# A change to a kernel

A Trainium2 kernel in raw Bass. Each change is traced through the code before it is run; then its result is given, and at the end why.

## The inputs

From the reference program:

~~~python
kernel_name = 'mk_adaln_attn_ffn_d1_seqx_r8_a2a8ef'
~~~

The reference program's inputs, by name, type and shape:

~~~text
x: float32 [64, 32, 512]
itok_B_0_15: int32 [64]
itok_B_2_6: int32 [64]
L0_cond_weights: float32 [16, 32, 32]
L0_attn_qkv_w: float32 [12288, 512]
L0_attn_out_w: float32 [512, 4096]
L0_attn_gate_w: float32 [4096, 512]
L0_attn_norm_w: float32 [4096]
L0_cond2_W_gate: float32 [1376, 512]
L0_cond2_W_up: float32 [1376, 512]
L0_cond2_W_down: float32 [512, 1376]
L0_cond2_A_gate: float32 [1, 16, 16, 512]
L0_cond2_B_gate: float32 [1, 16, 1376, 16]
L0_cond2_A_up: float32 [1, 16, 16, 512]
L0_cond2_B_up: float32 [1, 16, 1376, 16]
L0_cond2_A_down: float32 [1, 16, 16, 1376]
L0_cond2_B_down: float32 [1, 16, 512, 16]
L0_ffn_weight_real: float32 [512, 512]
L0_ffn_bias: float32 [512]
~~~

## The kernel

This version passes the check below. Parts that the changes do not touch are left out, as marked.

~~~python
from contextlib import ExitStack
import numpy as np
import concourse.bass as bass
from concourse import mybir
F32 = mybir.dt.float32
F32R = mybir.dt.float32r
I32 = mybir.dt.int32
U32 = mybir.dt.uint32
ALU = mybir.AluOpType
ACT = mybir.ActivationFunctionType
P = 128
BATCH, SEQ, HID = 64, 32, 512
TOK = BATCH * SEQ
KH = HID // P
NT = 512
NC = TOK // NT
TILES = TOK // P
TPC = NT // P
BPC = NT // SEQ
HEADS, D = 32, 128
CONDS, RANK = 16, 16
F = 1376
FC = -(-F // P)
EPS = 1e-5
HD = HEADS * D
UNITS = HEADS * NC
FUNITS = FC * NC
Q, K, G, O = range(4)
GB = P // RANK
GT = GB * SEQ
NG = TOK // GT
GPC = NT // GT
LAST = UNITS - NC
FW_AT = [0, HID, 2 * HID, 3 * HID]
FP = len(FW_AT) - 1
def wait(eng, sem, value):
    if not isinstance(value, int) or value > 0:
        eng.wait_ge(sem, value)
def ck(c):
    return slice(c * NT, (c + 1) * NT)
def col(n, w=P):
    return slice(n * w, (n + 1) * w)
def build(nc, x_tok, x_t, cond_idx, rank_idx, consts, eye, cond_w, head_w, v_w, misc, a_w,
          ffn_w, b_w, bdown_w, lin_n, lin_t, bias, out):
    with ExitStack() as ctx:
        def sem(name):
            return ctx.enter_context(nc.semaphore(name))
        def sb(name, shape, dt=F32, scope=ctx):
            return scope.enter_context(nc.sbuf_tensor(name, shape, dt))
        banks = [ctx.enter_context(nc.psum_tensor(f"bank{n}", [P, NT], F32)) for n in range(8)]
        bank_q, bank_k, bank_g, bank_v, bank_s, bank_o, bank_x0, bank_x1 = banks
        bank_out = [bank_x0, bank_x1]
        bank_rank = [bank_s, bank_g]
        bank_f = [bank_s, bank_o, bank_x0, bank_x1]
        bank_bd = [bank_v, bank_q]
        acc = sb("acc", [P, KH, TOK])
        hx_hi = sb("hx_hi", [P, KH, TOK], F32R)
        hx_lo = sb("hx_lo", [P, KH, TOK], F32R)
        sq_acc = sb("sq_acc", [P, TOK])
        const = sb("const", [P, 2 + GB])
        cidx = sb("cidx", [P, TILES], I32)
        ridx = sb("ridx", [P, NG], I32)
        fidx = sb("fidx", [P, 2, NG], U32)
        fstep = sb("fstep", [P, NG], U32)
        aidx = sb("aidx", [P, NG], U32)
        ones = sb("ones", [P, P])
        ident = sb("ident", [P, P])
        bias_sb = sb("bias_sb", [P, KH])
        alpha = sb("alpha", [P, KH])
        att = ExitStack()
        v_hi = sb("v_hi", [P, KH, 2 * D], F32R, att)
        v_lo = sb("v_lo", [P, KH, 2 * D], F32R, att)
        raw_v = sb("raw_v", [P, KH, 2 * D], F32, att)
        raw = sb("raw", [P, 4, HID], F32, att)
        w_hi, w_lo = [None, None], [None, None]
        w_hi[0] = sb("w_hi0", [P, 4, HID], F32R, att)
        w_lo[0] = sb("w_lo0", [P, 4, HID], F32R, att)
        mixw = sb("mixw", [P, TILES, P], F32, att)
        gath = sb("gath", [P, TILES, SEQ], F32, att)
# ... lines 80 to 105 left out
        td = sb("td", [P, TOK])
        bdg = [sb(f"bdg{n}", [P, GPC, HID]) for n in range(2)]
# ... lines 108 to 114 left out
                fa_hi = sb("fa_hi", [P, NT], F32R, ffn)
                fa_lo = sb("fa_lo", [P, NT], F32R, ffn)
# ... lines 117 to 120 left out
        la_lo = sb("la_lo", [P, 2, GPC * P], F32R, ffn)
        sg = sq_acc[:, 0:NT]
        ft = sq_acc[:, NT:2 * NT]
        ffn.close()
        lin_stage = ExitStack()
        lin_tt = sb("lin_tt", [P, KH, HID], F32, lin_stage)
        lin_stage.close()
        sgn = sb("sgn", [P, KH, HID], F32R)
        bdg.append(sb("bdg2", [P, GPC, HID]))
        res = sb("res", [P, 4, NT])
        y_lo = rk_lo[:, :, :].rearrange("p a (o n) -> p a o n", o=KH)
        y_hi = rk_hi[:, :, :].rearrange("p a (o n) -> p a o n", o=KH)
        lin_rows = [fraw[:, col(k, HID)] for k in range(KH - 1)] + [sq_acc[:, 2 * NT:2 * NT + HID]]
        ld_small, ones_set, ld_late = sem("ld_small"), sem("ones_set"), sem("ld_late")
        ld_gath = [sem(f"ld_gath{c}") for c in range(NC)]
# ... lines 136 to 140 left out
        mix_done, mix_hi, mix_lo = sem("mix_done"), sem("mix_hi"), sem("mix_lo")
        acc_zero = sem("acc_zero")
        wh_done, wl_done, vh_done, vl_done = sem("wh_done"), sem("wl_done"), sem("vh_done"), sem("vl_done")
        q_done, k_done, g_done, v_done = sem("q_done"), sem("k_done"), sem("g_done"), sem("v_done")
        s_done, o_done, out_done = sem("s_done"), sem("o_done"), sem("out_done")
        q_sil, k_sil, v_sil, g_tanh, sq_done = sem("q_sil"), sem("k_sil"), sem("v_sil"), sem("g_tanh"), sem("sq_done")
        s_masked, t1_done, goh_done, go_done = sem("s_masked"), sem("t1_done"), sem("goh_done"), sem("go_done")
        sq_added, out_acc = sem("sq_added"), sem("out_acc")
        ld_xt = [sem(f"ld_xt{c}") for c in range(NC)]
        ld_ag = [sem(f"ld_ag{n}") for n in range(4)]
        ridx_done, rk_hi_done, rk_lo_done = sem("ridx_done"), sem("rk_hi_done"), sem("rk_lo_done")
        fidx_done, fidx_seen, at_done, at_copied = sem("fidx_done"), sem("fidx_seen"), sem("at_done"), sem("at_copied")
        ss_done, ms_done, rec_done, rstd_done = sem("ss_done"), sem("ms_done"), sem("rec_done"), sem("rstd_done")
        nrm_done, x1_done, x1_hi, x1_lo = sem("nrm_done"), sem("x1_done"), sem("x1_hi"), sem("x1_lo")
        rank_done, rank_masked, facc_zero = sem("rank_done"), sem("rank_masked"), sem("facc_zero")
        ld_f = [sem(f"ld_f{p}") for p in range(FP)]
        ld_lw = [sem(f"ld_lw{p}") for p in range(2)]
        lbh_done, lbl_done, lah_done, lal_done = sem("lbh_done"), sem("lbl_done"), sem("lah_done"), sem("lal_done")
        la_done, td_done, td_acc = sem("la_done"), sem("td_done"), sem("td_acc")
        fh_done, fl_done = sem("fh_done"), sem("fl_done")
        fg_done, fu_done, fo_done = sem("fg_done"), sem("fu_done"), sem("fo_done")
        fg_sil, fact_done, fah_done, fal_done, f_acc = sem("fg_sil"), sem("fact_done"), sem("fah_done"), sem("fal_done"), sem("f_acc")
        ld_bd = [sem(f"ld_bd{n}") for n in range(3)]
        ld_ln, ld_lt, sgn_done, alpha_done = sem("ld_ln"), sem("ld_lt"), sem("sgn_done"), sem("alpha_done")
        td_masked, bd_done, y_done, yh_done, yl_done = sem("td_masked"), sem("bd_done"), sem("y_done"), sem("yh_done"), sem("yl_done")
        lin_done, res_act, res_a, res_done = sem("lin_done"), sem("res_act"), sem("res_a"), sem("res_done")
        stored = [sem(f"stored{r}") for r in range(4)]
        def bank_mix(n):
            return banks[n] if n < KH else [bank_o, bank_x0, bank_x1][(n - KH) % 3]
        x_tiles = acc[:, :, :].rearrange("p k (a n) -> p (k a) n", n=HID)
        def three(pe, dst, w_h, w_l, x_h, x_l, first, last):
            pe.matmul(dst, w_h, x_h, start=first, stop=False)
            pe.matmul(dst, w_h, x_l, start=False, stop=False)
            return pe.matmul(dst, w_l, x_h, start=False, stop=last)
        block = ctx.enter_context(nc.Block())
        @block.sync
        def _(sp):
            sp.dma_start(cidx[:, :], cond_idx).then_inc(ld_small, 16)
            sp.dma_start(const[:, :], consts).then_inc(ld_small, 16)
            def load_x(c):
                at = slice(c * TPC, (c + 1) * TPC)
                sp.dma_start(x_tiles[:, at, :], x_tok[:, at, :]).then_inc(ld_x[c], 16)
            load_x(0)
            sp.wait_ge(ld_gath[0], 16 * TPC)
            sp.dma_start(raw_v[:, :, :], v_w[0]).then_inc(ld_v, 16)
            for p in range(4):
                sp.dma_start(raw[:, p, :], head_w[0, p]).then_inc(ld_w[p], 16)
            load_x(1)
            load_x(2)
            load_x(3)
            sp.dma_start(ridx[:, :], rank_idx).then_inc(ld_late, 16)
            sp.dma_start(bias_sb[:, :], bias).then_inc(ld_late, 16)
            sp.dma_start(ident[:, :], eye).then_inc(ld_late, 16)
            def load_head(n):
                for p in range(4):
                    sp.wait_ge(wl_done, 4 * n + p - 3)
                    sp.dma_start(raw[:, p, :], head_w[bass.ds(n, 1), p].rearrange("a p n -> p (a n)")
                                 ).then_inc(ld_w[p], 16)
            load_head(1)
            with sp.Fori(1, HEADS // 2) as m:
                sp.wait_ge(vl_done, 2 * m)
                sp.dma_start(raw_v[:, :, :], v_w[bass.ds(m, 1)].rearrange("a p k n -> p (a k) n")
                             ).then_inc(ld_v, 16)
                load_head(2 * m)
                load_head(2 * m + 1)
            sp.wait_ge(out_acc, 4 * LAST)
            for c in range(NC):
                if c == NC - 1:
                    sp.wait_ge(out_acc, 4 * UNITS)
                sp.dma_start(x_at[c], x_t[:, c, :]).then_inc(ld_xt[c], 16)
            for p in range(FP):
                sp.dma_start(fraw[:, FW_AT[p]:FW_AT[p + 1]], ffn_w[0, :, FW_AT[p]:FW_AT[p + 1]]
                             ).then_inc(ld_f[p], 16)
            with sp.Fori(1, FC) as f:
                for p in range(FP):
                    sp.wait_ge(fl_done, FP * f + p - FP + 1)
                    sp.dma_start(fraw[:, FW_AT[p]:FW_AT[p + 1]],
                                 ffn_w[bass.ds(f, 1), :, FW_AT[p]:FW_AT[p + 1]].rearrange("a p n -> p (a n)")
                                 ).then_inc(ld_f[p], 16)
            sp.wait_ge(fl_done, FP * FC)
            for o in range(KH):
                sp.dma_start(lin_rows[o], lin_n[o]).then_inc(ld_ln, 16)
            sp.wait_ge(fo_done, KH * (FUNITS - NC))
            sp.dma_start(lin_tt[:, :, :], lin_t).then_inc(ld_lt, 16)
            for n in range(NC * KH):
                c, o = n // KH, n % KH
                sp.wait_ge(res_done, n + 1)
                sp.dma_start(out[o, :, ck(c)], res[:, n % 4, :]).then_inc(stored[n % 4], 16)
            for r in range(4):
                sp.wait_ge(stored[r], 16 * NC * KH // 4)
        @block.gpsimd
        def _(pool):
# ... lines 233 to 239 left out
            def load_misc(n, par):
                pool.dma_start(mb[:, par, :], misc[bass.ds(n, 1)].rearrange("a p n -> p (a n)")
                               ).then_inc(ld_m[par], 16)
# ... lines 243 to 245 left out
            for c in range(NC):
                pool.memset(acc[:, :, ck(c)], 0.0).then_inc(acc_zero, 1)
            with pool.Fori(1, HEADS // 2) as m:
                for par in range(2):
                    pool.wait_ge(go_done, 8 * m - 4 + 4 * par)
                    load_misc(2 * m + par, par)
            def gather_a(g):
                if g >= 4:
                    pool.wait_ge(at_done, g - 3)
                pool.indirect_dma_start(ag[g % 4], None, a_w,
                                        bass.IndirectOffsetOnAxis(ap=aidx[:, g:g + 1], axis=0)
                                        ).then_inc(ld_ag[g % 4], 16)
            def gather_lora(slot, par, c):
                for g in range(GPC):
                    n = GPC * c + g
                    pool.indirect_dma_start(lraw[:, slot, g, :], None, b_w,
                                            bass.IndirectOffsetOnAxis(ap=fidx[:, par, n:n + 1], axis=0)
                                            ).then_inc(ld_lw[slot], 16)
            def gather_bdown(c):
                for g in range(GPC):
                    n = GPC * c + g
                    pool.indirect_dma_start(bdg[c % 3][:, g, :], None, bdown_w,
                                            bass.IndirectOffsetOnAxis(ap=aidx[:, n:n + 1], axis=0)
                                            ).then_inc(ld_bd[c % 3], 16)
            def split_x1(c):
                pool.wait_ge(x1_hi, c + 1)
                pool.tensor_tensor(hx_lo[:, :, ck(c)], acc[:, :, ck(c)], hx_hi[:, :, ck(c)].bitcast(F32),
                                   ALU.subtract).then_inc(x1_lo, 1)
            pool.wait_ge(ridx_done, 3)
            pool.wait_ge(out_acc, 4 * LAST)
# ... lines 276 to 288 left out
            for c in range(NC):
                pool.wait_ge(rank_done, GPC * (c + 1))
                pool.memset(acc[:, :, ck(c)], 0.0).then_inc(facc_zero, 1)
            pool.memset(td[:, :], 0.0).then_inc(facc_zero, 1)
            def next_lora(m, j):
                u, c, par, f = 8 * m + j, j % 4, j // 4 % 2, 2 * m + j // 4
                pool.wait_ge(lbl_done, u - 1)
                pool.wait_ge(la_done, u - 1)
                if c == 0 and not (isinstance(f, int) and f < 2):
                    pool.tensor_tensor(fidx[:, par, :], fidx[:, par, :], fstep[:, :], ALU.add
                                       ).then_inc(fidx_done, 1)
                    pool.wait_ge(fidx_done, f)
                pool.sem_inc(fidx_seen, 1)
                gather_lora(j % 2, par, c)
            pool.wait_ge(fidx_done, 1)
            for j in range(2, 8):
                next_lora(0, j)
            gather_bdown(0)
            gather_bdown(1)
            with pool.Fori(1, FUNITS // 8) as m:
                for j in range(8):
                    next_lora(m, j)
            for j in range(FUNITS % 8):
                next_lora(FUNITS // 8, j)
            pool.wait_ge(fo_done, KH * (FUNITS - NC))
            gather_bdown(2)
            pool.wait_ge(bd_done, KH)
            gather_bdown(3)
        @block.tensor
        def _(pe):
            def mix(c):
                pe.wait_ge(ld_x[c], 16)
                pe.wait_ge(mixw_done, 4 * (c + 1))
                for k in range(KH):
                    n = KH * c + k
                    if n > KH + 2:
                        pe.wait_ge(mix_lo, n - 2)
                    for t in range(TPC):
                        mm = pe.matmul(bank_mix(n)[:, col(t)], x_tiles[:, c * TPC + t, col(k)],
                                       mixw[:, c * TPC + t, :], start=True, stop=True)
                    mm.then_inc(mix_done, 1)
            def project(par, part, c, dst, done):
                for k in range(KH):
                    mm = three(pe, dst[:, :], w_hi[par][:, part, col(k)], w_lo[par][:, part, col(k)],
                               hx_hi[:, k, ck(c)], hx_lo[:, k, ck(c)], k == 0, k == KH - 1)
                mm.then_inc(done, 1)
            def project_v(c, half):
                for t in range(2 * half, 2 * half + 2):
                    at = col(c * TPC + t)
                    for k in range(KH):
                        mm = three(pe, bank_v[:, col(t % 2, 2 * D)], hx_hi[:, k, at], hx_lo[:, k, at],
                                   v_hi[:, k, :], v_lo[:, k, :], k == 0, k == KH - 1)
                mm.then_inc(v_done, 1)
            def attend(u, v, par, c):
                pe.wait_ge(s_masked, u + 1)
                pe.wait_ge(v_sil, 2 * v)
                wait(pe, t1_done, u)
                wait(pe, sq_done, u)
                for t in range(TPC):
                    mm = pe.matmul(bank_o[:, col(t)], vt[:, c * TPC + t, col(par)], sm[:, col(t)],
                                   start=True, stop=True)
                mm.then_inc(o_done, 1)
            def project_out(u, par, n):
                g = 4 * u + n
                if n == 0:
                    pe.wait_ge(go_done, u + 1)
                if not isinstance(g, int) or g > 1:
                    pe.wait_ge(out_acc, g - 1)
                three(pe, bank_out[n % 2][:, :], w_hi[par][:, O, col(n)], w_lo[par][:, O, col(n)],
                      go_hi[:, :], go_lo[:, :], True, True).then_inc(out_done, 1)
            def unit(i, j, mixing=False):
                u, c, par, h, m = 8 * i + j, j % 4, j // 4 % 2, 2 * i + j // 4, i + j // 8
                bc, bpar, bh, bm = (j - 1) % 4, (j - 1) // 4 % 2, 2 * i + (j - 1) // 4, i + (j - 1) // 8
                if par == 0:
                    if c == 0:
# ... lines 364 to 393 left out
                for t in range(TPC):
                    mm = pe.matmul(bank_s[:, col(t)], kt[:, col(t)], qt[:, col(t)], start=True, stop=True)
                mm.then_inc(s_done, 1)
                if j > 0:
                    project_out(u - 1, bpar, 2)
# ... lines 399 to 409 left out
            def sum_squares(c):
                pe.wait_ge(sq_added, LAST + c + 1)
                wait(pe, ms_done, c)
                pe.matmul(bank_v[:, :], ones[:, :], sq_acc[:, ck(c)], start=True, stop=True
                          ).then_inc(ss_done, 1)
# ... lines 415 to 419 left out
            def transpose_a(g):
                pe.wait_ge(ld_ag[g % 4], 16 * (g // 4) + 16)
                wait(pe, at_copied, 2 * g)
                for m in range(2):
                    for k in range(KH):
                        mm = pe.transpose(banks[m][:, col(k)], ag[g % 4][:, col(KH * m + k)], ident[:, :])
                mm.then_inc(at_done, 1)
            pe.wait_ge(q_sil, UNITS)
            pe.wait_ge(k_sil, UNITS)
# ... lines 429 to 433 left out
            for g in range(NG):
# ... lines 435 to 445 left out
                for m in range(2):
                    for k in range(KH):
                        mm = pe.matmul(bank_rank[g % 2][:, col(m, GT)], agt[:, g % 2, col(KH * m + k)],
                                       acc[:, k, col(g, GT)], start=(k == 0), stop=(k == KH - 1))
                mm.then_inc(rank_done, 1)
            def transpose_la(u, slot, chunk_loads):
                pe.wait_ge(ld_lw[slot], 16 * GPC * chunk_loads)
                wait(pe, lal_done, u)
                for g in range(GPC):
                    mm = pe.transpose(bank_v[:, col(g)], lraw[:, slot, g, col(2)], ident[:, :])
                mm.then_inc(la_done, 1)
            def up_or_gate(u, j, part, c, dst, done):
                par, slot = j // 4 % 2, j % 2
# ... lines 459 to 464 left out
                for g in range(GPC):
                    at = col(GPC * c + g, GT)
                    mm = three(pe, dst[:, col(g, GT)], lb_hi[:, slot, g, col(part)],
                               lb_lo[:, slot, g, col(part)], rk_hi[:, part, at], rk_lo[:, part, at],
                               False, g == GPC - 1)
                mm.then_inc(done, 1)
            def down_ranks(u, j):
                pe.wait_ge(fal_done, u + 1)
                pe.wait_ge(lal_done, u + 1)
                wait(pe, td_acc, u)
                for g in range(GPC):
                    mm = three(pe, bank_g[:, col(g, GT)], la_hi[:, j % 2, col(g)], la_lo[:, j % 2, col(g)],
                               fa_hi[:, col(g, GT)], fa_lo[:, col(g, GT)], True, True)
                mm.then_inc(td_done, 1)
            def funit(i, j, front=True):
                u, c, par, f = 8 * i + j, j % 4, j // 4 % 2, 2 * i + j // 4
                bpar, bf = (j - 1) // 4 % 2, 2 * i + (j - 1) // 4
                def downs():
                    for n in range(KH):
                        g = KH * (u - 1) + n
                        if n == 0 and (j - 1) % 4 == 0:
                            pe.wait_ge(fl_done, FP * bf + FP)
                        if not isinstance(g, int) or g > 3:
                            pe.wait_ge(f_acc, g - 3)
                        at = slice(FW_AT[2] + n * P, FW_AT[2] + (n + 1) * P)
                        three(pe, bank_f[n][:, :], fw_hi[bpar][:, at], fw_lo[bpar][:, at],
                              fa_hi[:, :], fa_lo[:, :], True, True).then_inc(fo_done, 1)
                if front:
                    if isinstance(i, int) and i == 0:
                        pe.wait_ge(x1_lo, c + 1)
                    if isinstance(i, int) and i == 0 and j < NC:
                        pe.wait_ge(rk_lo_done, c + 1)
                    if c == 0:
                        pe.wait_ge(fl_done, FP * f + 1)
                    wait(pe, fg_sil, u)
                    up_or_gate(u, j, 0, c, bank_q, fg_done)
                if j > 0:
                    down_ranks(u - 1, j - 1)
                    downs()
                if front:
                    if not (isinstance(i, int) and u == FUNITS - 1):
                        transpose_la(u + 1, (j + 1) % 2, 4 * i + (j + 1) // 2 + 1)
                    if c == 0:
                        pe.wait_ge(fl_done, FP * f + 2)
                    wait(pe, fact_done, u)
                    up_or_gate(u, j, 1, c, bank_k, fu_done)
            pe.wait_ge(ms_done, NC)
            transpose_la(0, 0, 1)
            funit(0, 0)
            pe.wait_ge(rank_masked, NG)
            funit(0, 1)
            pe.wait_ge(x1_lo, NC)
            pe.wait_ge(rk_lo_done, NC)
            with pe.Fori(0, FC // 2 - 1) as i:
                for j in range(2, 10):
                    funit(i, j)
            def bdown(c):
                pe.wait_ge(td_masked, c + 1)
                pe.wait_ge(ld_bd[c % 3], 16 * GPC * (c // 3 + 1))
                for o in range(KH):
                    n = KH * c + o
                    if n >= 2:
                        pe.wait_ge(y_done, n - 1)
                    for g in range(GPC):
                        mm = pe.matmul(bank_bd[n % 2][:, col(g, GT)], bdg[c % 3][:, g, col(o)],
                                       td[:, col(GPC * c + g, GT)], start=True, stop=True)
                    mm.then_inc(bd_done, 1)
            for j in range(2, 12):
                funit(FC // 2 - 1, j)
            pe.wait_ge(lal_done, FUNITS)
            pe.wait_ge(fg_sil, FUNITS)
            bdown(0)
            funit(FC // 2 - 1, 12, front=False)
            bdown(1)
            bdown(2)
            def linear(c):
                pe.wait_ge(yl_done, KH * (c + 1))
                for o in range(KH):
                    n = KH * c + o
                    if n >= 4:
                        pe.wait_ge(res_act, n - 3)
                    for k in range(KH):
                        pe.matmul(banks[4 + n % 4][:, :], sgn[:, k, col(o)], y_hi[:, c % 2, k, :],
                                  start=(k == 0), stop=False)
                        mm = pe.matmul(banks[4 + n % 4][:, :], sgn[:, k, col(o)], y_lo[:, c % 2, k, :],
                                       start=False, stop=(k == KH - 1))
                    mm.then_inc(lin_done, 1)
            bdown(NC - 1)
            pe.wait_ge(f_acc, KH * FUNITS)
            pe.wait_ge(sgn_done, KH)
            for c in range(NC):
                linear(c)
        @block.scalar
        def _(act):
            def head_hi(n, p, par):
                act.wait_ge(ld_w[p], 16 * n + 16)
                act.activation(w_hi[par][:, p, :], raw[:, p, :], ACT.Copy).then_inc(wh_done, 1)
            def v_hi_half(m, half):
                if half == 0:
                    act.wait_ge(ld_v, 16 * m + 16)
                at = slice(2 * half, 2 * half + 2)
                act.activation(v_hi[:, at, :], raw_v[:, at, :], ACT.Copy).then_inc(vh_done, 1)
            def mix_his(c, ks=range(KH)):
                for k in ks:
                    act.wait_ge(mix_done, KH * c + k + 1)
                    act.activation(hx_hi[:, k, ck(c)], bank_mix(KH * c + k)[:, :], ACT.Copy
                                   ).then_inc(mix_hi, 1)
            def silu_v(u_v, c, half):
                act.wait_ge(v_done, 2 * u_v + half + 1)
                act.activation(vt[:, c * TPC + 2 * half:c * TPC + 2 * half + 2, :],
                               bank_v[:, :].rearrange("p (t n) -> p t n", t=2), ACT.Silu).then_inc(v_sil, 1)
            def square(u):
                act.wait_ge(o_done, u + 1)
                wait(act, sq_added, u)
                act.activation(sq[:, :], bank_o[:, :], ACT.Square).then_inc(sq_done, 1)
            def unit(i, j, ahead=True, extra=None):
                u, c, par, h, m = 8 * i + j, j % 4, j // 4 % 2, 2 * i + j // 4, i + j // 8
                if par == 0:
                    silu_v(4 * m + c, c, 0)
                act.wait_ge(q_done, u + 1)
                act.activation(qt[:, :], bank_q[:, :], ACT.Silu).then_inc(q_sil, 1)
                if j > 0:
                    square(u - 1)
# ... lines 588 to 595 left out
                act.wait_ge(k_done, u + 1)
                act.activation(kt[:, :], bank_k[:, :], ACT.Silu).then_inc(k_sil, 1)
                act.wait_ge(g_done, u + 1)
                wait(act, t1_done, u)
                act.activation(tg[:, :], bank_g[:, :], ACT.Tanh, scale=0.5).then_inc(g_tanh, 1)
            mix_his(0, (0, 1))
            v_hi_half(0, 0)
# ... lines 603 to 614 left out
            def root(c):
                act.wait_ge(rec_done, c + 1)
                act.activation(sq_acc[:, ck(c)], sq_acc[:, ck(c)], ACT.Sqrt).then_inc(rstd_done, 1)
            def x1_his(c):
                act.wait_ge(x1_done, c + 1)
                act.activation(hx_hi[:, :, ck(c)], acc[:, :, ck(c)], ACT.Copy).then_inc(x1_hi, 1)
            def copy_at(g):
                act.wait_ge(at_done, g + 1)
                if g >= 2:
                    act.wait_ge(rank_done, g - 1)
                for m in range(2):
                    act.activation(agt[:, g % 2, col(m, HID)], banks[m][:, :], ACT.Copy
                                   ).then_inc(at_copied, 1)
            def between():
                root(1)
                x1_his(0)
# ... lines 631 to 646 left out
            def ffn_hi(f, p, par):
                act.wait_ge(ld_f[p], 16 * f + 16)
                at = slice(FW_AT[p], FW_AT[p + 1])
                act.activation(fw_hi[par][:, at], fraw[:, at], ACT.Copy).then_inc(fh_done, 1)
            def ranks_hi(c):
                act.wait_ge(rank_masked, GPC * (c + 1))
                act.activation(rk_hi[:, :, ck(c)], rk[:, :, ck(c)], ACT.Copy).then_inc(rk_hi_done, 1)
            def lora_hi(u, slot, slot_loads):
                act.wait_ge(ld_lw[slot], 16 * GPC * slot_loads)
                act.activation(lb_hi[:, slot, :, :], lraw[:, slot, :, 0:2 * P], ACT.Copy).then_inc(lbh_done, 1)
                act.wait_ge(la_done, u + 1)
                act.activation(la_hi[:, slot, :], bank_v[:, 0:GPC * P], ACT.Copy).then_inc(lah_done, 1)
            def funit(i, j, ahead=True):
                u, c, par, f = 8 * i + j, j % 4, j // 4 % 2, 2 * i + j // 4
                act.wait_ge(fg_done, u + 1)
                wait(act, fact_done, u)
                act.activation(sg, bank_q[:, :], ACT.Silu).then_inc(fg_sil, 1)
                if ahead and c < FP:
                    ffn_hi(f + 1, c, 1 - par)
                if isinstance(u, int) and u < 2:
                    for later in range(u + 1, 2 * u + 2):
                        ranks_hi(later)
                if not (isinstance(i, int) and u == FUNITS - 1):
                    lora_hi(u + 1, (j + 1) % 2, 4 * i + (j + 1) // 2 + 1)
                act.wait_ge(fact_done, u + 1)
                act.activation(fa_hi[:, :], ft, ACT.Copy).then_inc(fah_done, 1)
            act.wait_ge(x1_done, NC)
            act.wait_ge(at_done, NG)
            ranks_hi(0)
            ffn_hi(0, 0, 0)
            lora_hi(0, 0, 1)
            ffn_hi(0, 1, 0)
            ffn_hi(0, 2, 0)
            funit(0, 0)
            funit(0, 1)
            with act.Fori(0, FC // 2 - 1) as i:
                for j in range(2, 10):
                    funit(i, j)
            for j in range(2, 12):
                funit(FC // 2 - 1, j, ahead=j < 8)
                if j == 9:
                    act.wait_ge(ld_ln, 16 * KH)
                    for o in range(KH):
                        act.activation(lin_rows[o], lin_rows[o], ACT.Abs, scale=1.0 / HID,
                                       accum_out=alpha[:, o:o + 1]).then_inc(alpha_done, 1)
                if j == 11:
                    act.wait_ge(ld_lt, 16)
                    for k in range(KH):
                        act.activation(sgn[:, k, :], lin_tt[:, k, :], ACT.Sign).then_inc(sgn_done, 1)
            act.wait_ge(fo_done, KH * FUNITS)
            def y_his(c):
                for o in range(KH):
                    n = KH * c + o
                    act.wait_ge(y_done, n + 1)
                    if c >= 2 and o == 0:
                        act.wait_ge(lin_done, KH * (c - 1))
                    act.activation(y_hi[:, c % 2, o, :], acc[:, o, ck(c)], ACT.Copy).then_inc(yh_done, 1)
            y_his(0)
            for c in range(NC):
                if c + 1 < NC:
                    y_his(c + 1)
                if c == 0:
                    act.wait_ge(alpha_done, KH)
                for o in range(KH):
                    n = KH * c + o
                    act.wait_ge(lin_done, n + 1)
                    if n >= 4:
                        act.wait_ge(stored[n % 4], 16 * (n // 4))
                    act.activation(res[:, n % 4, :], banks[4 + n % 4][:, :], ACT.Identity,
                                   scale=alpha[:, o:o + 1], bias=bias_sb[:, o:o + 1]).then_inc(res_act, 1)
        @block.vector
        def _(dve):
            dve.wait_ge(ld_small, 32)
            dve.tensor_scalar(gidx[:, :], cidx[:, :], float(SEQ), const[:, 0:1], ALU.mult, ALU.add
                              ).then_inc(idx_done, 1)
            dve.memset(mixw[:, :, :], 0.0).then_inc(mixw_zero, 1)
            def head_lo(n, p, par):
                dve.wait_ge(wh_done, 4 * n + p + 1)
                dve.tensor_tensor(w_lo[par][:, p, :], raw[:, p, :], w_hi[par][:, p, :].bitcast(F32),
                                  ALU.subtract).then_inc(wl_done, 1)
            def v_lo_half(m, half):
                dve.wait_ge(vh_done, 2 * m + half + 1)
                at = slice(2 * half, 2 * half + 2)
                dve.tensor_tensor(v_lo[:, at, :], raw_v[:, at, :], v_hi[:, at, :].bitcast(F32),
                                  ALU.subtract).then_inc(vl_done, 1)
            def mixing_weights(c):
                ts = slice(c * TPC, (c + 1) * TPC)
                dve.wait_ge(ld_gath[c], 16 * TPC)
                for b in range(4):
                    rows = slice(SEQ * b, SEQ * (b + 1))
                    dve.tensor_copy(mixw[rows, ts, rows], gath[rows, ts, :]).then_inc(mixw_done, 1)
            def mix_los(c, ks=range(KH)):
                for k in ks:
                    dve.wait_ge(mix_hi, KH * c + k + 1)
                    dve.tensor_tensor(hx_lo[:, k, ck(c)], bank_mix(KH * c + k)[:, :],
                                      hx_hi[:, k, ck(c)].bitcast(F32), ALU.subtract).then_inc(mix_lo, 1)
            dve.wait_ge(mixw_zero, 1)
            mixing_weights(0)
# ... lines 745 to 753 left out
            def mask_s(u, par):
                dve.wait_ge(s_done, u + 1)
                dve.tensor_tensor(sm[:, :].rearrange("p (t n) -> p t n", t=TPC),
                                  bank_s[:, :].rearrange("p (t n) -> p t n", t=TPC),
                                  mb[:, par, 0:P].unsqueeze(1).to_broadcast([P, TPC, P]),
                                  ALU.mult).then_inc(s_masked, 1)
            def gate_o(u, par, c):
                dve.wait_ge(g_tanh, u + 1)
                dve.wait_ge(sq_done, u + 1)
                dve.scalar_tensor_tensor(out=t1[:, :], in0=tg[:, :], scalar=1.0, in1=bank_o[:, :],
                                         op0=ALU.add, op1=ALU.mult).then_inc(t1_done, 1)
                dve.wait_ge(t1_done, u + 1)
                dve.tensor_scalar(go_hi[:, :], t1[:, :], mb[:, par, P:P + 1], None, ALU.mult
# ... lines 767 to 773 left out
            def add_out(u, c, n):
                dve.wait_ge(out_done, 4 * u + n + 1)
                dve.tensor_tensor(acc[:, n, ck(c)], acc[:, n, ck(c)], bank_out[n % 2][:, :], ALU.add
                                  ).then_inc(out_acc, 1)
            def unit(i, j, ahead=True, extra=None):
                u, c, par, h, m = 8 * i + j, j % 4, j // 4 % 2, 2 * i + j // 4, i + j // 8
                bc, bpar = (j - 1) % 4, (j - 1) // 4 % 2
# ... lines 781 to 813 left out
            def mean(c):
                at = sq_acc[:, ck(c)]
                dve.wait_ge(ss_done, c + 1)
                dve.tensor_scalar(at, bank_v[:, :], 4.0 / HD, EPS, ALU.mult, ALU.add).then_inc(ms_done, 1)
                dve.wait_ge(ms_done, c + 1)
                dve.reciprocal(at, at).then_inc(rec_done, 1)
            def scale_o(c):
                at = acc[:, :, ck(c)]
                dve.wait_ge(rstd_done, c + 1)
                dve.tensor_tensor(at, at, sq_acc[:, ck(c)].unsqueeze(1).to_broadcast([P, KH, NT]),
                                  ALU.mult).then_inc(nrm_done, 1)
            def add_x(c):
                at = acc[:, :, ck(c)]
                dve.wait_ge(nrm_done, c + 1)
                dve.wait_ge(ld_xt[c], 16)
                dve.tensor_tensor(at, at, x_c[c], ALU.add).then_inc(x1_done, 1)
            def mask_ranks(g):
                dve.wait_ge(rank_done, g + 1)
                dve.tensor_tensor(rk[:, :, col(g, GT)].rearrange("p m (b s) -> p m b s", s=SEQ),
                                  bank_rank[g % 2][:, :].rearrange("p (m b s) -> p m b s", m=2, s=SEQ),
                                  const[:, 2:2 + GB].unsqueeze(1).unsqueeze(3).to_broadcast([P, 2, GB, SEQ]),
                                  ALU.mult).then_inc(rank_masked, 1)
            for j in range(2, 8):
                unit(HEADS // 2 - 1, j, ahead=j < 4,
                     extra={6: lambda: scale_o(0), 7: lambda: scale_o(1)}.get(j))
                if j in (6, 7):
# ... lines 840 to 853 left out
            scale_o(3)
            add_x(3)
            mask_ranks(4)
            mask_ranks(5)
            def ranks_lo(c):
                dve.wait_ge(rk_hi_done, c + 1)
                dve.tensor_tensor(rk_lo[:, :, ck(c)], rk[:, :, ck(c)], rk_hi[:, :, ck(c)].bitcast(F32),
                                  ALU.subtract).then_inc(rk_lo_done, 1)
            def lora_lo(u, slot):
                dve.wait_ge(lbh_done, u + 1)
                dve.tensor_tensor(lb_lo[:, slot, :, :], lraw[:, slot, :, 0:2 * P],
                                  lb_hi[:, slot, :, :].bitcast(F32), ALU.subtract).then_inc(lbl_done, 1)
                dve.wait_ge(lah_done, u + 1)
                dve.tensor_tensor(la_lo[:, slot, :], bank_v[:, 0:GPC * P],
                                  la_hi[:, slot, :].bitcast(F32), ALU.subtract).then_inc(lal_done, 1)
            def ffn_lo(f, p, par):
                dve.wait_ge(fh_done, FP * f + p + 1)
                at = slice(FW_AT[p], FW_AT[p + 1])
                dve.tensor_tensor(fw_lo[par][:, at], fraw[:, at], fw_hi[par][:, at].bitcast(F32),
                                  ALU.subtract).then_inc(fl_done, 1)
            def add_down(u, c, n):
                dve.wait_ge(fo_done, KH * u + n + 1)
                dve.tensor_tensor(acc[:, n, ck(c)], acc[:, n, ck(c)], bank_f[n][:, :], ALU.add
                                  ).then_inc(f_acc, 1)
            def funit(i, j, front=True, ahead=True):
                u, c, par, f = 8 * i + j, j % 4, j // 4 % 2, 2 * i + j // 4
                bc = (j - 1) % 4
                if j > 0:
                    dve.wait_ge(td_done, u)
                    dve.tensor_tensor(td[:, ck(bc)], td[:, ck(bc)], bank_g[:, :], ALU.add
                                      ).then_inc(td_acc, 1)
                    for n in range(KH):
                        add_down(u - 1, bc, n)
                if ahead and c < FP:
                    ffn_lo(f + 1, c, 1 - par)
                if isinstance(u, int) and u < 2:
                    for later in range(u + 1, 2 * u + 2):
                        ranks_lo(later)
                if front:
                    if not (isinstance(i, int) and u == FUNITS - 1):
                        lora_lo(u + 1, (j + 1) % 2)
                    dve.wait_ge(fu_done, u + 1)
                    dve.wait_ge(fg_sil, u + 1)
                    dve.tensor_tensor(ft, sg, bank_k[:, :], ALU.mult).then_inc(fact_done, 1)
                    dve.wait_ge(fah_done, u + 1)
                    dve.tensor_tensor(fa_lo[:, :], ft, fa_hi[:, :].bitcast(F32), ALU.subtract
                                      ).then_inc(fal_done, 1)
            ranks_lo(0)
            ffn_lo(0, 0, 0)
            lora_lo(0, 0)
            mask_ranks(6)
            mask_ranks(7)
            ffn_lo(0, 1, 0)
            ffn_lo(0, 2, 0)
            funit(0, 0)
            dve.wait_ge(facc_zero, 1 + NC)
            funit(0, 1)
            with dve.Fori(0, FC // 2 - 1) as i:
                for j in range(2, 10):
                    funit(i, j)
            def mask_td(c):
                dve.wait_ge(td_acc, FUNITS - NC + c + 1)
                at = td[:, ck(c)].rearrange("p (g b s) -> p g b s", g=GPC, s=SEQ)
                half = const[:, 2:2 + GB].unsqueeze(1).unsqueeze(3).to_broadcast([P, GPC, GB, SEQ])
                dve.tensor_tensor(at, at, half, ALU.mult).then_inc(td_masked, 1)
            def add_bdown(c):
                for o in range(KH):
                    n = KH * c + o
                    dve.wait_ge(bd_done, n + 1)
                    dve.tensor_tensor(acc[:, o, ck(c)], acc[:, o, ck(c)], bank_bd[n % 2][:, :], ALU.add
                                      ).then_inc(y_done, 1)
            for j in range(2, 13):
                funit(FC // 2 - 1, j, front=j < 12, ahead=j < 8)
                if j == 11:
                    add_bdown(0)
                if j >= 9:
                    mask_td(j - 9)
            add_bdown(1)
            def y_los(c):
                for o in range(KH):
                    n = KH * c + o
                    dve.wait_ge(yh_done, n + 1)
                    dve.tensor_tensor(y_lo[:, c % 2, o, :], acc[:, o, ck(c)],
                                      y_hi[:, c % 2, o, :].bitcast(F32), ALU.subtract).then_inc(yl_done, 1)
            y_los(0)
            add_bdown(2)
            add_bdown(3)
            for c in range(NC):
                if c + 1 < NC:
                    y_los(c + 1)
                for o in range(KH):
                    n = KH * c + o
                    r = res[:, n % 4, :]
                    dve.wait_ge(res_act, n + 1)
                    dve.tensor_tensor(r, r, hx_hi[:, o, ck(c)].bitcast(F32), ALU.add).then_inc(res_a, 1)
                    dve.wait_ge(res_a, n + 1)
                    dve.tensor_tensor(r, r, hx_lo[:, o, ck(c)].bitcast(F32), ALU.add).then_inc(res_done, 1)
def decay_masks():
    layer, layers = 1, 32
    base = np.float32(1.0 / 2.0 ** (8.0 / HEADS))
    factor = np.float32(1.0 - layer / (layers - 1 + 1e-05) + 1e-05)
    slope = base ** (np.arange(HEADS, dtype=np.float32) + 1) * factor
    diff = np.arange(SEQ)[None, :] - np.arange(SEQ)[:, None]
    one = np.where(diff >= 0, np.exp(-slope[:, None, None] * np.maximum(diff, 0)), 0.0) * 0.5
    full = np.zeros((HEADS, P, P), np.float32)
    for b in range(P // SEQ):
        full[:, b * SEQ:(b + 1) * SEQ, b * SEQ:(b + 1) * SEQ] = one
    return full
def kernel(**inputs):
# ... lines 963 to 967 left out
    def chunked(w):
        return np.asarray(w).reshape(-1, KH, P).transpose(2, 1, 0)
# ... lines 970 to 979 left out
    def padded(w, axis):
        shape = list(w.shape)
        shape[axis] = FC * P - F
        return np.concatenate([w, np.zeros(shape, w.dtype)], axis)
    def hidden(w):
        return padded(np.asarray(w), 0).reshape(FC, P, KH, P).transpose(0, 3, 2, 1).reshape(FC, P, HID)
# ... lines 986 to 988 left out
    def ranks(w):
        w = padded(np.asarray(w)[0], 1).transpose(0, 2, 1).reshape(CONDS * RANK, FC, P)
        return w.transpose(1, 0, 2).reshape(FC * CONDS * RANK, P)
# ... lines 992 to 1014 left out
    args = {n: nc.dram_tensor(n + "_dram", a.shape, mybir.dt.from_np(a.dtype), kind="ExternalInput").ap()
            for n, a in arrays.items()}
    out = nc.dram_tensor("out_dram", (KH, P, TOK), F32, kind="ExternalOutput").ap()
# ... lines 1018 to 1022 left out
~~~

## The check

Each version is built for the chip and then run in the instruction-level simulator with its race detector on. The run must end, and the outputs must be finite and agree with the reference within bounds. A version can fail by a data race, a semaphore race, a deadlock, NaN or inf, wrong values, a read of memory that it has not written, or a refusal by the build. The simulator fills memory that was never written with NaN and refuses most reads of bytes that still belong to an earlier tile.

## Change 1, to the kernel above

~~~diff
--- before.py
+++ after.py
@@ -52,7 +52,7 @@
         bank_out = [bank_x0, bank_x1]
         bank_rank = [bank_s, bank_g]
         bank_f = [bank_s, bank_o, bank_x0, bank_x1]
-        bank_bd = [bank_v, bank_q]
+        bank_bd = [bank_v, bank_q, bank_k]
         acc = sb("acc", [P, KH, TOK])
         hx_hi = sb("hx_hi", [P, KH, TOK], F32R)
         hx_lo = sb("hx_lo", [P, KH, TOK], F32R)
@@ -162,7 +162,7 @@
         fg_sil, fact_done, fah_done, fal_done, f_acc = sem("fg_sil"), sem("fact_done"), sem("fah_done"), sem("fal_done"), sem("f_acc")
         ld_bd = [sem(f"ld_bd{n}") for n in range(3)]
         ld_ln, ld_lt, sgn_done, alpha_done = sem("ld_ln"), sem("ld_lt"), sem("sgn_done"), sem("alpha_done")
-        td_masked, bd_done, y_done, yh_done, yl_done = sem("td_masked"), sem("bd_done"), sem("y_done"), sem("yh_done"), sem("yl_done")
+        td_masked, bd_done, y_done, yh_done, yl0_done, yl_done = sem("td_masked"), sem("bd_done"), sem("y_done"), sem("yh_done"), sem("yl0_done"), sem("yl_done")
         lin_done, res_act, res_a, res_done = sem("lin_done"), sem("res_act"), sem("res_a"), sem("res_done")
         stored = [sem(f"stored{r}") for r in range(4)]
         def bank_mix(n):
@@ -314,6 +314,10 @@
             gather_bdown(2)
             pool.wait_ge(bd_done, KH)
             gather_bdown(3)
+            for o in range(KH):
+                pool.wait_ge(yh_done, o + 1)
+                pool.tensor_tensor(y_lo[:, 0, o, :], acc[:, o, ck(0)], y_hi[:, 0, o, :].bitcast(F32),
+                                   ALU.subtract).then_inc(yl0_done, 1)
         @block.tensor
         def _(pe):
             def mix(c):
@@ -523,10 +527,12 @@
                 pe.wait_ge(ld_bd[c % 3], 16 * GPC * (c // 3 + 1))
                 for o in range(KH):
                     n = KH * c + o
-                    if n >= 2:
-                        pe.wait_ge(y_done, n - 1)
+                    if n == 2:
+                        pe.wait_ge(fact_done, FUNITS)
+                    if n >= 3:
+                        pe.wait_ge(y_done, n - 2)
                     for g in range(GPC):
-                        mm = pe.matmul(bank_bd[n % 2][:, col(g, GT)], bdg[c % 3][:, g, col(o)],
+                        mm = pe.matmul(bank_bd[n % 3][:, col(g, GT)], bdg[c % 3][:, g, col(o)],
                                        td[:, col(GPC * c + g, GT)], start=True, stop=True)
                     mm.then_inc(bd_done, 1)
             for j in range(2, 12):
@@ -538,7 +544,7 @@
             bdown(1)
             bdown(2)
             def linear(c):
-                pe.wait_ge(yl_done, KH * (c + 1))
+                pe.wait_ge(yl_done if c else yl0_done, KH * max(c, 1))
                 for o in range(KH):
                     n = KH * c + o
                     if n >= 4:
@@ -693,7 +699,7 @@
                     act.wait_ge(ld_lt, 16)
                     for k in range(KH):
                         act.activation(sgn[:, k, :], lin_tt[:, k, :], ACT.Sign).then_inc(sgn_done, 1)
-            act.wait_ge(fo_done, KH * FUNITS)
+            act.wait_ge(fu_done, FUNITS)
             def y_his(c):
                 for o in range(KH):
                     n = KH * c + o
@@ -875,13 +881,14 @@
                 dve.wait_ge(fo_done, KH * u + n + 1)
                 dve.tensor_tensor(acc[:, n, ck(c)], acc[:, n, ck(c)], bank_f[n][:, :], ALU.add
                                   ).then_inc(f_acc, 1)
-            def funit(i, j, front=True, ahead=True):
+            def add_td(u, c):
+                dve.wait_ge(td_done, u + 1)
+                dve.tensor_tensor(td[:, ck(c)], td[:, ck(c)], bank_g[:, :], ALU.add).then_inc(td_acc, 1)
+            def funit(i, j, ahead=True):
                 u, c, par, f = 8 * i + j, j % 4, j // 4 % 2, 2 * i + j // 4
                 bc = (j - 1) % 4
                 if j > 0:
-                    dve.wait_ge(td_done, u)
-                    dve.tensor_tensor(td[:, ck(bc)], td[:, ck(bc)], bank_g[:, :], ALU.add
-                                      ).then_inc(td_acc, 1)
+                    add_td(u - 1, bc)
                     for n in range(KH):
                         add_down(u - 1, bc, n)
                 if ahead and c < FP:
@@ -889,15 +896,14 @@
                 if isinstance(u, int) and u < 2:
                     for later in range(u + 1, 2 * u + 2):
                         ranks_lo(later)
-                if front:
-                    if not (isinstance(i, int) and u == FUNITS - 1):
-                        lora_lo(u + 1, (j + 1) % 2)
-                    dve.wait_ge(fu_done, u + 1)
-                    dve.wait_ge(fg_sil, u + 1)
-                    dve.tensor_tensor(ft, sg, bank_k[:, :], ALU.mult).then_inc(fact_done, 1)
-                    dve.wait_ge(fah_done, u + 1)
-                    dve.tensor_tensor(fa_lo[:, :], ft, fa_hi[:, :].bitcast(F32), ALU.subtract
-                                      ).then_inc(fal_done, 1)
+                if not (isinstance(i, int) and u == FUNITS - 1):
+                    lora_lo(u + 1, (j + 1) % 2)
+                dve.wait_ge(fu_done, u + 1)
+                dve.wait_ge(fg_sil, u + 1)
+                dve.tensor_tensor(ft, sg, bank_k[:, :], ALU.mult).then_inc(fact_done, 1)
+                dve.wait_ge(fah_done, u + 1)
+                dve.tensor_tensor(fa_lo[:, :], ft, fa_hi[:, :].bitcast(F32), ALU.subtract
+                                  ).then_inc(fal_done, 1)
             ranks_lo(0)
             ffn_lo(0, 0, 0)
             lora_lo(0, 0)
@@ -920,22 +926,25 @@
                 for o in range(KH):
                     n = KH * c + o
                     dve.wait_ge(bd_done, n + 1)
-                    dve.tensor_tensor(acc[:, o, ck(c)], acc[:, o, ck(c)], bank_bd[n % 2][:, :], ALU.add
+                    dve.tensor_tensor(acc[:, o, ck(c)], acc[:, o, ck(c)], bank_bd[n % 3][:, :], ALU.add
                                       ).then_inc(y_done, 1)
-            for j in range(2, 13):
-                funit(FC // 2 - 1, j, front=j < 12, ahead=j < 8)
+            for j in range(2, 12):
+                funit(FC // 2 - 1, j, ahead=j < 8)
                 if j == 11:
                     add_bdown(0)
                 if j >= 9:
                     mask_td(j - 9)
+            add_td(FUNITS - 1, NC - 1)
+            mask_td(NC - 1)
             add_bdown(1)
+            for n in range(KH):
+                add_down(FUNITS - 1, NC - 1, n)
             def y_los(c):
                 for o in range(KH):
                     n = KH * c + o
                     dve.wait_ge(yh_done, n + 1)
                     dve.tensor_tensor(y_lo[:, c % 2, o, :], acc[:, o, ck(c)],
                                       y_hi[:, c % 2, o, :].bitcast(F32), ALU.subtract).then_inc(yl_done, 1)
-            y_los(0)
             add_bdown(2)
             add_bdown(3)
             for c in range(NC):
~~~

### Trace

1. Hunks in order, with KH=4, NC=4, GPC=2, FP=3, FC=11, FUNITS=44.
 - `bank_bd` gains `bank_k`.
 - A semaphore `yl0_done` is added.
 - Pool: four subtracts into `y_lo[:, 0, o, :]` after `gather_bdown(3)`, each after `yh_done`.
 - PE `bdown`: bank `n % 3`; `fact_done` at n=2, `y_done, n - 2` from n=3.
 - PE `linear`: chunk 0 waits on `yl0_done`, the others on `yl_done` at KH*c.
 - ACT: the wait before `y_his` becomes `fu_done, FUNITS` instead of `fo_done, KH * FUNITS`.
 - DVE: `add_td` is factored out and `front` is dropped.
 - DVE tail: `add_td(43, 3)`, `mask_td(3)`, `add_bdown(1)`, `add_down(43, 3, n)`, then `add_bdown(2)` and `(3)`. `y_los(0)` is gone.

2. Does the three-bank rotation free each bank before it is rewritten? Products n=0..15 go to v,q,k,v,q,k,...; n=15 goes to v. Product n overwrites the bank of n-3. `pe.wait_ge(y_done, n - 2)` means adds 0..n-3 are complete. For n=3, y_done 1 covers add 0 on bank_v; for n=8, y_done 6 covers add 5 on bank_k; for n=15, y_done 13 covers add 12 on bank_v. DVE reads `bank_bd[n % 3]` with the same index.

3. Are the three banks free of FFN readers on first use? n=0 writes bank_v, whose last readers are the la_hi and la_lo of unit 43, closed by `pe.wait_ge(lal_done, FUNITS)`. n=1 writes bank_q, whose Silu reader is closed by `pe.wait_ge(fg_sil, FUNITS)`. n=2 writes bank_k, read by `ft = sg * bank_k`, which increments fact_done; unit 43 makes it 44, exactly the new wait. PE's own last write to bank_k (up_or_gate part 1 of u=43) precedes all this. Later, `funit(.., 12, front=False)` uses bank_g and bank_f = s,o,x0,x1, and `linear` uses `banks[4..7]`, the same four. None is v, q or k.

4. Can the new wait at n=2 hang? DVE reaches fact(43) at j=11. It needs td_done 43 and fo_done up to 172, both issued by PE in funit j=11, then fu_done 44 and fg_sil 44, which come before bdown(0) completes anything. ACT gives fg_sil 44 at its j=11, after the j=9 `ld_ln` wait, which needs fl_done 33 (reached when DVE finishes f=10 at j=6). bdown(0) needs td_masked 1, set at DVE j=9 by td_acc 41. No cycle here.

5. The rest of the tail is walked for deadlock. DVE after fact waits fah_done 44 (ACT, after fact_done), then runs add_bdown(0). PE n=3 needs y_done 1, which arrives. DVE then does mask_td(2) with td_acc 43. `add_td(43, 3)` needs td_done 44, from PE funit 12 after bdown(0); PE there needs fal_done 44 and td_acc 43, both met. downs(43) needs f_acc 169..172, set by add_down(42) at j=11. Next PE runs bdown(1) with y_done 2..5; DVE runs mask_td(3) and add_bdown(1).

6. bdown(2): n=8..11 needs y_done 6..9. y_done 9 is the first add of add_bdown(2), reached after add_down(43), whose fo_done 173..176 PE issued before bdown(1). bd_done 9 is available by then (n=8 needs only y_done 6). bdown(3) needs td_masked 4 and ld_bd[0] at 64; the pool issues gather 3 at bd_done 4, before its new subtracts. f_acc reaches 176 before add_bdown(2). All proceed.

7. The move of add_down(43) is the delicate part: it updates acc chunk 3, and add_bdown(3) updates the same bytes on the same engine. The Trainium skill warns that the DVE drain does not make a same-engine read-after-write safe. Is there a semaphore path? Add n=12 waits bd_done 13. PE's n=12 waited y_done 10, the completion of add n=9, which is queued behind all four add_downs on a strict FIFO engine. So add_down(43) is complete before bd_done 13. The former path through td_masked 4 is lost, yet this one holds.

8. Same question for other chunks. Chunk 0's last add_down is u=40, f_acc 161..164; PE downs(42) waited up to f_acc 168 before bdown(0). Chunk 1 (u=41) ends at 168, also covered. Chunk 2 (u=42) ends at 172, covered by downs(43). The td update: `mask_td(3)` waits td_acc 44, and the earlier td write of that slice is covered by PE's wait on td_acc 43 before td_done 44.

9. ACT's weaker wait: y_hi aliases rk_hi. rk_hi and rk_lo are read by PE only in up_or_gate among the printed lines (459 to 464 are left out inside it); the last is part 1 of u=43, whose final matmul carries fu_done 44. The following down_ranks and downs read la, fa and fw. So `act.wait_ge(fu_done, FUNITS)` suffices for y_hi. Does the old fo_done wait protect anything else later on ACT? `res` is written only after lin_done, and PE waits `f_acc, KH * FUNITS` before linear, which implies more than fo_done 176. sgn is written earlier, as before.

10. Pool's new work: y_lo aliases rk_lo; each subtract waits yh_done o+1, hence ACT's fu_done wait, hence PE's last rk_lo read. acc[:, o, chunk 0] is final at y_done o+1, which y_his waited for, and nothing writes that chunk afterwards. y_hi[:, 0, o] was written by the counted ACT copy. Operands are SBUF only, F32 minus bitcast F32 into F32R, the same form as `split_x1` on pool; GpSimd touches no PSUM. Each is [128, 512] on both sides.

11. Consumption: linear(0) waits yl0_done 4, exactly the four pool increments. DVE now runs y_los(1..3), so yl_done ends at 12; linear(1) waits 4, linear(2) 8, linear(3) 12. Each semaphore has one incrementing engine. Could slot 0 be overwritten early? y_his(2) waits lin_done 4, and y_los(2) waits yh_done 9, so PE has finished linear(0), which followed the pool writes. Slot 1 for c=3 waits lin_done 8.

12. ACT after y_his(0) does y_his(1) on y_done 5..8, independent of the pool, then waits lin_done 1. PE reaches linear(0) after bdown(3), f_acc 176 and sgn_done. DVE's y_los(1) follows add_bdown(3) and needs yh_done 5..8, already coming; its res adds need res_act. The order closes without a cycle.

13. Residue: the DVE calls `funit(0, 0)`, `funit(i, j)` and the tail with `ahead=` fit the new signature; no `front` remains there. j=12's former extras were inactive (ahead false, u past 2). One semaphore is added and no SBUF. gate_o, unit, kernel and part of up_or_gate are partly left out; the diff does not alter them.

14. Weighing: no fault was found. The riskiest new access is add_down(43) moved next to add_bdown on chunk 3, closed by `pe.wait_ge(y_done, n - 2)` at n=12; next is bank_k at n=2, closed by `pe.wait_ge(fact_done, FUNITS)`. The forecast is that the version passes.

Verdict before the run: it passes the check (chance of passing: 91 in 100).

### Result

The version passed the check.

## Why change 1 passed

A near version failed with a semaphore race:

~~~text
SemaphoreRace: DVE (I-6276) increments semaphore 206:yl_done from 4 to 5 and is not ordered after PE (I-4155)'s wait for it >= 4, which can be met by Pool (I-611) (incremented it to 1), Pool (I-613) (incremented it to 2), Pool (I-615) (incremented it to 3), Pool (I-617) (incremented it to 4) and also by Pool (I-611) (incremented it to 1), Pool (I-613) (incremented it to 2), Pool (I-615) (incremented it to 3) and this update: on hardware the wait may pass after either.
~~~

From that version to this one:

~~~diff
--- before.py
+++ after.py
@@ -163,5 +163,5 @@
         ld_bd = [sem(f"ld_bd{n}") for n in range(3)]
         ld_ln, ld_lt, sgn_done, alpha_done = sem("ld_ln"), sem("ld_lt"), sem("sgn_done"), sem("alpha_done")
-        td_masked, bd_done, y_done, yh_done, yl_done = sem("td_masked"), sem("bd_done"), sem("y_done"), sem("yh_done"), sem("yl_done")
+        td_masked, bd_done, y_done, yh_done, yl0_done, yl_done = sem("td_masked"), sem("bd_done"), sem("y_done"), sem("yh_done"), sem("yl0_done"), sem("yl_done")
         lin_done, res_act, res_a, res_done = sem("lin_done"), sem("res_act"), sem("res_a"), sem("res_done")
         stored = [sem(f"stored{r}") for r in range(4)]
@@ -318,5 +318,5 @@
                 pool.wait_ge(yh_done, o + 1)
                 pool.tensor_tensor(y_lo[:, 0, o, :], acc[:, o, ck(0)], y_hi[:, 0, o, :].bitcast(F32),
-                                   ALU.subtract).then_inc(yl_done, 1)
+                                   ALU.subtract).then_inc(yl0_done, 1)
         @block.tensor
         def _(pe):
@@ -545,5 +545,5 @@
             bdown(2)
             def linear(c):
-                pe.wait_ge(yl_done, KH * (c + 1))
+                pe.wait_ge(yl_done if c else yl0_done, KH * max(c, 1))
                 for o in range(KH):
                     n = KH * c + o
~~~

The place most easily broken is the hand-off of chunk 0's `y_lo`. The subtract moved to Pool, while DVE still makes chunks 1 to 3. `pe.wait_ge(yl_done if c else yl0_done, KH * max(c, 1))` and the Pool's `.then_inc(yl0_done, 1)` keep it right: `yl0_done` has only four Pool increments, and `yl_done` only DVE's twelve, waited for at 4, 8 and 12.

The near version counted both on `yl_done`. The message says that PE (I-4155)'s wait for 4 can be met by four Pool increments, or by three of them (I-611, I-613, I-615) and DVE (I-6276). The code agrees. DVE's `y_los(1)` waits for `yh_done` 5, which ACT reaches from `y_done`, with no wait for Pool's fourth subtract or for PE's linear(0). On the second path PE could read `y_lo[:, 0, 3, :]` unfinished (not run).

The rule comes from the message: an increment that could also meet a wait must be ordered after that wait or after the increments that the wait counted. Separate semaphores remove the second source.

The other moves hold by the code: `pe.wait_ge(fact_done, FUNITS)` frees `bank_k` before product 2, and `y_done, n - 2` frees each of the three banks before reuse.

On a chip. No chip run of this version is shown, and a pass in the simulator leaves that open.

The trace in hindsight. The forecast was right. Step 11 decided it: "Each semaphore has one incrementing engine", with counts of 4 for `yl0_done` and 12 for `yl_done`, which match the code. Step 14 ranks the moved add_down(43) and `bank_k` as the riskiest; the near version shows the shared counter as a demonstrated risk, which step 11 had already closed. Step 9 rests partly on left-out lines of up_or_gate, and step 13 sets aside gate_o, unit and kernel. The pass settles, for the checker only, the doubts on `bank_k`, the moved add_down(43), the weaker `fu_done` wait and the tail's freedom from deadlock.

To carry over. When part of a counted stage moves to another engine, check that a wait for the first part's count cannot be met by the other engine's increments; here the moved part got its own semaphore, and the waits for the other chunks were renumbered.
